# Reordered unit schedule per batch chunk, with two-chunk rings for embeddings and their transposes and row sums rebalanced over three engines

A Trainium2 kernel in raw Bass, reviewed for correctness before it was run.

## The reference

~~~python
import numpy as np
import jax
import jax.numpy as jnp
def _softmax(x, axis=-1):
    return jax.nn.softmax(x, axis=axis)
def _gelu(x):
    return jax.nn.gelu(x, approximate=True)
def _silu(x):
    return jax.nn.silu(x)
def _sigmoid(x):
    return jax.nn.sigmoid(x)
def _layernorm(x, axis=-1, eps=1e-05):
    m = jnp.mean(x, axis=axis, keepdims=True)
    v = jnp.var(x, axis=axis, keepdims=True)
    return (x - m) / jnp.sqrt(v + eps)
def _scatter_add(tgt, idx, src, axis=0):
    return tgt.at[idx].add(src)
def _segment_sum(src, seg, n):
    return jax.ops.segment_sum(src, seg, n)
kernel_name = 'mk_dlrm_tower_d1_rec_r8_cc7332'
def setup_inputs(seed: int=0):
    np.random.seed(seed)
    _w = jnp.asarray
    def _rec_inputs():
        import jax
        import jax.numpy as jnp
        _tk = jax.random.key(seed)
        dense_ctx = jax.random.normal(jax.random.fold_in(_tk, 190), (512, 16), jnp.float32)
        ids = jnp.stack([jax.random.randint(jax.random.fold_in(_tk, 200 + f), (512,), 0, v, jnp.int32) for f, v in enumerate([125000, 1000, 12500, 1000, 1250, 12500, 12500, 1000, 12500, 125000, 1250, 1250, 12500, 1250, 1000, 1000, 1250, 125000, 12500, 1000, 1000, 1250, 1250, 12500, 12500, 1250, 1000, 1000, 1000, 1000, 1250, 1000])], axis=1)
        tbl_0 = 0.05 * jax.random.normal(jax.random.fold_in(_tk, 500 + 0), (125000, 64), jnp.float32)
        tbl_1 = 0.05 * jax.random.normal(jax.random.fold_in(_tk, 500 + 1), (1000, 64), jnp.float32)
        tbl_2 = 0.05 * jax.random.normal(jax.random.fold_in(_tk, 500 + 2), (12500, 64), jnp.float32)
        tbl_3 = 0.05 * jax.random.normal(jax.random.fold_in(_tk, 500 + 3), (1000, 64), jnp.float32)
        tbl_4 = 0.05 * jax.random.normal(jax.random.fold_in(_tk, 500 + 4), (1250, 64), jnp.float32)
        tbl_5 = 0.05 * jax.random.normal(jax.random.fold_in(_tk, 500 + 5), (12500, 64), jnp.float32)
        tbl_6 = 0.05 * jax.random.normal(jax.random.fold_in(_tk, 500 + 6), (12500, 64), jnp.float32)
        tbl_7 = 0.05 * jax.random.normal(jax.random.fold_in(_tk, 500 + 7), (1000, 64), jnp.float32)
        tbl_8 = 0.05 * jax.random.normal(jax.random.fold_in(_tk, 500 + 8), (12500, 64), jnp.float32)
        tbl_9 = 0.05 * jax.random.normal(jax.random.fold_in(_tk, 500 + 9), (125000, 64), jnp.float32)
        tbl_10 = 0.05 * jax.random.normal(jax.random.fold_in(_tk, 500 + 10), (1250, 64), jnp.float32)
        tbl_11 = 0.05 * jax.random.normal(jax.random.fold_in(_tk, 500 + 11), (1250, 64), jnp.float32)
        tbl_12 = 0.05 * jax.random.normal(jax.random.fold_in(_tk, 500 + 12), (12500, 64), jnp.float32)
        tbl_13 = 0.05 * jax.random.normal(jax.random.fold_in(_tk, 500 + 13), (1250, 64), jnp.float32)
        tbl_14 = 0.05 * jax.random.normal(jax.random.fold_in(_tk, 500 + 14), (1000, 64), jnp.float32)
        tbl_15 = 0.05 * jax.random.normal(jax.random.fold_in(_tk, 500 + 15), (1000, 64), jnp.float32)
        tbl_16 = 0.05 * jax.random.normal(jax.random.fold_in(_tk, 500 + 16), (1250, 64), jnp.float32)
        tbl_17 = 0.05 * jax.random.normal(jax.random.fold_in(_tk, 500 + 17), (125000, 64), jnp.float32)
        tbl_18 = 0.05 * jax.random.normal(jax.random.fold_in(_tk, 500 + 18), (12500, 64), jnp.float32)
        tbl_19 = 0.05 * jax.random.normal(jax.random.fold_in(_tk, 500 + 19), (1000, 64), jnp.float32)
        tbl_20 = 0.05 * jax.random.normal(jax.random.fold_in(_tk, 500 + 20), (1000, 64), jnp.float32)
        tbl_21 = 0.05 * jax.random.normal(jax.random.fold_in(_tk, 500 + 21), (1250, 64), jnp.float32)
        tbl_22 = 0.05 * jax.random.normal(jax.random.fold_in(_tk, 500 + 22), (1250, 64), jnp.float32)
        tbl_23 = 0.05 * jax.random.normal(jax.random.fold_in(_tk, 500 + 23), (12500, 64), jnp.float32)
        tbl_24 = 0.05 * jax.random.normal(jax.random.fold_in(_tk, 500 + 24), (12500, 64), jnp.float32)
        tbl_25 = 0.05 * jax.random.normal(jax.random.fold_in(_tk, 500 + 25), (1250, 64), jnp.float32)
        tbl_26 = 0.05 * jax.random.normal(jax.random.fold_in(_tk, 500 + 26), (1000, 64), jnp.float32)
        tbl_27 = 0.05 * jax.random.normal(jax.random.fold_in(_tk, 500 + 27), (1000, 64), jnp.float32)
        tbl_28 = 0.05 * jax.random.normal(jax.random.fold_in(_tk, 500 + 28), (1000, 64), jnp.float32)
        tbl_29 = 0.05 * jax.random.normal(jax.random.fold_in(_tk, 500 + 29), (1000, 64), jnp.float32)
        tbl_30 = 0.05 * jax.random.normal(jax.random.fold_in(_tk, 500 + 30), (1250, 64), jnp.float32)
        tbl_31 = 0.05 * jax.random.normal(jax.random.fold_in(_tk, 500 + 31), (1000, 64), jnp.float32)
        _rk = jax.random.fold_in(_tk, 7)
        W_top1 = 0.0441942 * jax.random.normal(jax.random.fold_in(_tk, 801), (512, 512), jnp.float32)
        W_top2 = 0.0441942 * jax.random.normal(jax.random.fold_in(_tk, 802), (512, 256), jnp.float32)
        W_top3 = 0.0625 * jax.random.normal(jax.random.fold_in(_tk, 803), (256, 1), jnp.float32)
        b_top1 = jnp.zeros((512,), jnp.float32)
        b_top2 = jnp.zeros((256,), jnp.float32)
        return (dense_ctx, ids, tbl_0, tbl_1, tbl_2, tbl_3, tbl_4, tbl_5, tbl_6, tbl_7, tbl_8, tbl_9, tbl_10, tbl_11, tbl_12, tbl_13, tbl_14, tbl_15, tbl_16, tbl_17, tbl_18, tbl_19, tbl_20, tbl_21, tbl_22, tbl_23, tbl_24, tbl_25, tbl_26, tbl_27, tbl_28, tbl_29, tbl_30, tbl_31, W_top1, b_top1, W_top2, b_top2, W_top3)
    dense_ctx, ids, tbl_0, tbl_1, tbl_2, tbl_3, tbl_4, tbl_5, tbl_6, tbl_7, tbl_8, tbl_9, tbl_10, tbl_11, tbl_12, tbl_13, tbl_14, tbl_15, tbl_16, tbl_17, tbl_18, tbl_19, tbl_20, tbl_21, tbl_22, tbl_23, tbl_24, tbl_25, tbl_26, tbl_27, tbl_28, tbl_29, tbl_30, tbl_31, W_top1, b_top1, W_top2, b_top2, W_top3 = _rec_inputs()
    def _L0_rec_setup():
        import jax, jax.numpy as jnp
        import numpy as np
        FIELDS = 32
        EMBED = 64
        BATCH = 1024
        PAIR = FIELDS * (FIELDS - 1) // 2
        def _pair_ids(fields):
            pairs = np.array([(i, j) for i in range(fields - 1) for j in range(i + 1, fields)], dtype=np.int32)
            return (jnp.asarray(pairs[:, 0]), jnp.asarray(pairs[:, 1]))
        key = jax.random.key(seed)
        k1, k2 = jax.random.split(key)
        inputs = jax.random.normal(k1, (BATCH, FIELDS, EMBED), dtype=jnp.float32)
        w = 0.05 * jax.random.normal(k2, (PAIR, EMBED, EMBED), dtype=jnp.float32)
        return {'inputs': inputs, 'w': w}
    _L0_rec_all = _L0_rec_setup()
    _L0_rec_in = {k: v for k, v in _L0_rec_all.items() if k in ('w',)}
    del _L0_rec_all
    return {'dense_ctx': dense_ctx, 'ids': ids, 'tbl_0': tbl_0, 'tbl_1': tbl_1, 'tbl_2': tbl_2, 'tbl_3': tbl_3, 'tbl_4': tbl_4, 'tbl_5': tbl_5, 'tbl_6': tbl_6, 'tbl_7': tbl_7, 'tbl_8': tbl_8, 'tbl_9': tbl_9, 'tbl_10': tbl_10, 'tbl_11': tbl_11, 'tbl_12': tbl_12, 'tbl_13': tbl_13, 'tbl_14': tbl_14, 'tbl_15': tbl_15, 'tbl_16': tbl_16, 'tbl_17': tbl_17, 'tbl_18': tbl_18, 'tbl_19': tbl_19, 'tbl_20': tbl_20, 'tbl_21': tbl_21, 'tbl_22': tbl_22, 'tbl_23': tbl_23, 'tbl_24': tbl_24, 'tbl_25': tbl_25, 'tbl_26': tbl_26, 'tbl_27': tbl_27, 'tbl_28': tbl_28, 'tbl_29': tbl_29, 'tbl_30': tbl_30, 'tbl_31': tbl_31, 'W_top1': W_top1, 'b_top1': b_top1, 'W_top2': W_top2, 'b_top2': b_top2, 'W_top3': W_top3, 'L0_rec_w': _L0_rec_in['w']}
def reference(dense_ctx, ids, tbl_0, tbl_1, tbl_2, tbl_3, tbl_4, tbl_5, tbl_6, tbl_7, tbl_8, tbl_9, tbl_10, tbl_11, tbl_12, tbl_13, tbl_14, tbl_15, tbl_16, tbl_17, tbl_18, tbl_19, tbl_20, tbl_21, tbl_22, tbl_23, tbl_24, tbl_25, tbl_26, tbl_27, tbl_28, tbl_29, tbl_30, tbl_31, W_top1, b_top1, W_top2, b_top2, W_top3, L0_rec_w):
    import jax
    import jax.numpy as jnp
    def _L0_rec_ref(inputs, w):
        import jax, jax.numpy as jnp
        import numpy as np
        FIELDS = 32
        EMBED = 64
        BATCH = 1024
        PAIR = FIELDS * (FIELDS - 1) // 2
        def _pair_ids(fields):
            pairs = np.array([(i, j) for i in range(fields - 1) for j in range(i + 1, fields)], dtype=np.int32)
            return (jnp.asarray(pairs[:, 0]), jnp.asarray(pairs[:, 1]))
        ids_x, ids_y = _pair_ids(FIELDS)
        p = inputs[:, ids_x, :]
        q = inputs[:, ids_y, :]
        pw = jnp.einsum('bpi,pij->bpj', p, w)
        out = jnp.einsum('bpj,bpj->bp', pw, q)
        return out
    e = jnp.stack([tbl_0[ids[:, 0]], tbl_1[ids[:, 1]], tbl_2[ids[:, 2]], tbl_3[ids[:, 3]], tbl_4[ids[:, 4]], tbl_5[ids[:, 5]], tbl_6[ids[:, 6]], tbl_7[ids[:, 7]], tbl_8[ids[:, 8]], tbl_9[ids[:, 9]], tbl_10[ids[:, 10]], tbl_11[ids[:, 11]], tbl_12[ids[:, 12]], tbl_13[ids[:, 13]], tbl_14[ids[:, 14]], tbl_15[ids[:, 15]], tbl_16[ids[:, 16]], tbl_17[ids[:, 17]], tbl_18[ids[:, 18]], tbl_19[ids[:, 19]], tbl_20[ids[:, 20]], tbl_21[ids[:, 21]], tbl_22[ids[:, 22]], tbl_23[ids[:, 23]], tbl_24[ids[:, 24]], tbl_25[ids[:, 25]], tbl_26[ids[:, 26]], tbl_27[ids[:, 27]], tbl_28[ids[:, 28]], tbl_29[ids[:, 29]], tbl_30[ids[:, 30]], tbl_31[ids[:, 31]]], axis=1)
    z = _L0_rec_ref(e, L0_rec_w)
    z = z.reshape(z.shape[0], -1)
    h = jnp.concatenate([z, dense_ctx], axis=1)
    h = jnp.maximum(h @ W_top1 + b_top1, 0.0)
    h = jnp.maximum(h @ W_top2 + b_top2, 0.0)
    y = h @ W_top3
    return y
_drawn_inputs = setup_inputs
def setup_inputs(seed=0):
    import zlib
    import numpy as np
    out = dict(_drawn_inputs(seed))
    spreads = {'b_top1': (0.0, 0.1), 'b_top2': (0.0, 0.1)}
    factors = {'tbl_0': 6.385,
     'tbl_1': 6.276,
     'tbl_2': 6.088,
     'tbl_3': 6.251,
     'tbl_4': 4.962,
     'tbl_5': 6.122,
     'tbl_6': 5.944,
     'tbl_7': 5.289,
     'tbl_8': 5.962,
     'tbl_9': 5.735,
     'tbl_10': 6.242,
     'tbl_11': 5.129,
     'tbl_12': 5.207,
     'tbl_13': 5.271,
     'tbl_14': 5.662,
     'tbl_15': 5.547,
     'tbl_16': 5.424,
     'tbl_17': 6.175,
     'tbl_18': 5.146,
     'tbl_19': 5.368,
     'tbl_20': 5.792,
     'tbl_21': 5.583,
     'tbl_22': 5.76,
     'tbl_23': 6.19,
     'tbl_24': 6.027,
     'tbl_25': 5.515,
     'tbl_26': 5.587,
     'tbl_27': 6.062,
     'tbl_28': 5.813,
     'tbl_29': 5.884,
     'tbl_30': 5.893,
     'tbl_31': 5.97}
    for name, (base, spread) in spreads.items():
        noise = np.random.default_rng([zlib.crc32(name.encode()), seed]).standard_normal(out[name].shape)
        drawn = base * np.exp(spread * noise) if base else spread * noise
        out[name] = jnp.asarray(drawn.astype(out[name].dtype))
    for name, factor in factors.items():
        out[name] = (out[name] * factor).astype(out[name].dtype)
    return out
~~~

## The kernel before

This version passed the check below.

~~~python
from contextlib import ExitStack
import numpy as np
import concourse.bass as bass
from concourse import mybir
F32 = mybir.dt.float32
I32 = mybir.dt.int32
U32 = mybir.dt.uint32
ALU = mybir.AluOpType
ACT = mybir.ActivationFunctionType
AXIS = mybir.AxisListType
P = 128
FIELDS = 32
EMB = 64
BATCH = 512
BCH = BATCH // P
DENSE = 16
H1, H2 = 512, 256
N1, N2 = H1 // P, H2 // P
KP = FIELDS // 2
UNITS = []
for _j in range(KP // 4):
    for _k in range(4 * _j, 4 * _j + 4):
        UNITS += [("four", _k, 4 * _m) for _m in range(_j)]
        if _k % 4 >= 2:
            UNITS.append(("a" if _k % 4 == 2 else "b", _k, 4 * _j))
NU = len(UNITS)
NS = BCH * NU
TURNED = [2, 3, 4, 6, 9, 10, 11, 12, 15, 16, 19, 20, 21, 23, 24, 28]
SUMMED = [u for u in range(NU) if u not in TURNED]
NT, NA = len(TURNED), len(SUMMED)
ZCH = 4
ZA = 2
ZU = NA // ZA
Z_ORDER = [z for z in range(ZCH) if z != ZA - 1] + [ZA - 1]
assert NU == 32 and NT == 16 and all(UNITS[u][0] == "four" for u in TURNED)
assert ZCH * P == FIELDS * (FIELDS - 1) // 2 + DENSE
BY_VECTOR = [{0: 3, 4: 10, 5: 10, 7: 14, 10: 19, 12: 25, 13: 29}, {2: 6, 4: 9, 6: 12, 7: 17, 10: 19, 12: 22}, {1: 6, 4: 9, 5: 11, 8: 16, 10: 20, 12: 23, 14: 27}, {0: 4}]
BY_POOL = (2, 3, 4, 6, 7, 8, 9, 10, 11, 12, 15)
def step_a(a):
    return a // NA * NU + SUMMED[a % NA]
def step_b(b):
    return b // NT * NU + TURNED[b % NT]
def row_summer(b):
    if b // NT == BCH - 1 and b % NT in BY_POOL:
        return "pool"
    return "dve" if b % NT in BY_VECTOR[b // NT] else "act"
def rows_done(b, engine):
    return sum(row_summer(v) == engine for v in range(b + 1))
def slot_of(u, bank, slot):
    kind, k, m = UNITS[u]
    if kind == "four":
        return k, m + slot, False
    if kind == "a":
        d = m + 1 - bank
        return [(k, m, False), (k, m + 1, False), (k - 1, m, False), (d, d, True)][slot]
    d = m + 2 + bank
    return (d, d, True) if slot == 3 else (k, m + slot, False)
def z_row(u, bank, slot, r):
    if u in TURNED:
        b = TURNED.index(u)
        return (ZA + b // 8) * P + b % 8 * 16 + 8 * bank + 2 * slot + r
    a = SUMMED.index(u)
    return a // ZU * P + 32 * (2 * bank + slot % 2) + 2 * (2 * (a % ZU) + slot // 2) + r
UR = 3
PR = 6
RB = 6
SB = 4
WCH = 16
WU = NU // WCH
W_EARLY = 3
ROWS_LATE = 4
MULTS = {"four": 1, "a": 3, "b": 2}
def mults(t):
    return sum(MULTS[UNITS[v % NU][0]] for v in range(t + 1))
def first(c, k):
    return c * NU + next(u for u in range(NU) if any(k in slot_of(u, b, s)[:2] for b in range(2) for s in range(4)))
XN = [1, 4, 4, 4]
GROUPS = [(0, k, 1) for k in range(KP)] + [(c, k, XN[c]) for c in range(1, BCH) for k in range(0, KP, XN[c])]
NG = len(GROUPS)
AHEAD = [4, 3, 9, 9]
MLP_AT = {'z': 4, 'l1a': 7, 'l1b': 12, 'l2': 17, 'l3': 24}
USERS = [(max(-1, first(c, k) - AHEAD[c]), "x", g) for g, (c, k, _) in enumerate(GROUPS)]
USERS += [((c + 1) * NU + at, what, c) for c in range(BCH) for what, at in MLP_AT.items()
          if c < BCH - 1 or what != "l1b"]
USERS.sort(key=lambda v: (min(v[0], NS), v[1] != "x", v[0], v[2]))
TURNS = {t: [v[1:] for v in USERS if v[0] == t] for t in range(-1, NS)}
PLACE = {v[1:]: i for i, v in enumerate(USERS)}
GROUP_OF = {(c, k + i): g for g, (c, k, n) in enumerate(GROUPS) for i in range(n)}
SUMS_LATE = 3
SUMS = {min(NS, step_a(SB * i + SB - 1) + SUMS_LATE): i for i in range(BCH * NA // SB)}
def dlrm_tower(nc, tables, ids, w, dense, w1, b1, w2, b2, w3, ident, out):
    with ExitStack() as ctx:
        def sb(name, shape, dt=F32):
            return ctx.enter_context(nc.sbuf_tensor(name, shape, dt))
        def ps(name, shape):
            return ctx.enter_context(nc.psum_tensor(name, shape, F32))
        def sem(name):
            return ctx.enter_context(nc.semaphore(name))
        idx = sb("idx", [P, BCH, FIELDS], I32)
        identity = sb("identity", [P, P])
        emb = sb("emb", [P, BCH, FIELDS, EMB])
        eT = sb("eT", [P, KP, BATCH])
        ws = sb("ws", [P, NU, 4, P])
        prod = sb("prod", [P, PR, 2, 4, P])
        turned = sb("turned", [P, RB, 2 * 4 * 2, EMB])
        zB = sb("zB", [P, 2, NT * 16])
        select = sb("select", [P, 64])
        zT = sb("zT", [P, ZCH, BATCH])
        w1s = sb("w1s", [P, ZCH, H1])
        w2s = sb("w2s", [P, N1, H2])
        w3s = sb("w3s", [P, N2])
        b1s = sb("b1s", [P, N1])
        b2s = sb("b2s", [P, N2])
        h1 = sb("h1", [P, N1, P])
        h2 = sb("h2", [P, N2, P])
        y = sb("y", [1, BATCH])
        pu = ps("pu", [P, UR, 2, 4, P])
        pt = ps("pt", [P, 4, P])
        pz = ps("pz", [P, ZA, P])
        s_idx = sem("idx_in")
        s_ident = sem("identity_in")
        s_emb = [sem(f"emb_in{i}") for i in range(BCH * KP)]
        s_w = [sem(f"w_in{i}") for i in range(WCH)]
        s_dense = sem("dense_in")
        s_mlp = sem("mlp_in")
        zeroed = sem("select_zeroed")
        selected = sem("select_ready")
        xt_ready = sem("transposed")
        zt_ready = sem("z_transposed")
        pt_read = sem("pt_read")
        rows_act = sem("rows_by_scalar")
        rows_dve = sem("rows_by_vector")
        halved = sem("halved_by_gpsimd")
        rows_pool = sem("rows_by_gpsimd")
        u_ready = sem("u_ready")
        mult_done = sem("mult_done")
        sum_done = sem("sum_done")
        z_out = sem("z_in_sbuf")
        h1_ready = sem("h1_ready")
        h1_dve = sem("h1_by_vector")
        h2_ready = sem("h2_ready")
        h2_dve = sem("h2_by_vector")
        y_ready = sem("y_ready")
        stored = sem("stored")
        block = ctx.enter_context(nc.Block())
        last = BCH - 1
        Z_EARLY = step_a(last * NA + NA - ZU - 1) + 3
        def cols(c):
            return slice(c * P, (c + 1) * P)
        def by_vector(c, n, of):
            return c == last and n >= of // 2
        def l1_out(c, n):
            if c < last or n == 0:
                return pt[:, n, :]
            return pu[:, (NS + 1) % UR, 0, 0, :] if n == 1 else pu[:, NS % UR, n - 2, 0, :]
        def l2_out(c, n):
            return pu[:, (NS + 1) % UR, 1, 0, :] if by_vector(c, n, N2) else pt[:, n, :]
        @block.sync
        def _(sp):
            sp.dma_start(idx[:], ids).then_inc(s_idx, 16)
            sp.dma_start(identity[:], ident).then_inc(s_ident, 16)
            for i in range(WCH):
                if i >= W_EARLY:
                    sp.wait_ge(s_emb[i - W_EARLY], 16 * 2)
                sp.dma_start(ws[:, WU * i:WU * (i + 1), :, :], w[:, WU * i:WU * (i + 1), :, :]).then_inc(s_w[i], 16)
            sp.dma_start(zT[:, 0:ZA, :], dense).then_inc(s_dense, 16)
            sp.dma_start(w1s[:], w1).then_inc(s_mlp, 16)
            sp.dma_start(w2s[:], w2).then_inc(s_mlp, 16)
            sp.dma_start(w3s[:], w3).then_inc(s_mlp, 16)
            sp.dma_start(b1s[:], b1).then_inc(s_mlp, 16)
            sp.dma_start(b2s[:], b2).then_inc(s_mlp, 16)
            sp.wait_ge(pt_read, len(USERS))
            sp.dma_start(out, y[:]).then_inc(stored, 16)
            sp.wait_ge(stored, 16)
        @block.gpsimd
        def _(pool):
            pool.wait_ge(s_idx, 16)
            for c in range(BCH):
                for x in range(FIELDS):
                    if c:
                        pool.wait_ge(u_ready, (c - 1) * NU + x + 1)
                    nc.gpsimd.indirect_dma_start(
                        out=emb[:, c, x, :], out_offset=None, in_=tables[x],
                        in_offset=bass.IndirectOffsetOnAxis(ap=idx[:, c, x:x + 1].bitcast(U32), axis=0),
                    ).then_inc(s_emb[c * KP + x // 2], 16)
            for b in range(last * NT, BCH * NT):
                if row_summer(b) == "pool":
                    pool.wait_ge(mult_done, mults(step_b(b)))
                    pool.wait_ge(zt_ready, last - 1)
                    halves = rows_done(b - 1, "pool") * 5
                    t = turned[:, b % RB, :, :]
                    for i in range(5):
                        n = EMB >> i + 1
                        if i:
                            pool.wait_ge(halved, halves + i)
                        nc.gpsimd.tensor_tensor(t[:, :, 0:n], t[:, :, 0:n], t[:, :, n:2 * n], ALU.add).then_inc(halved, 1)
                    pool.wait_ge(halved, halves + 5)
                    z = zB[:, last % 2, b % NT * 16:b % NT * 16 + 16]
                    nc.gpsimd.tensor_tensor(z, t[:, :, 0], t[:, :, 1], ALU.add).then_inc(rows_pool, 1)
        @block.scalar
        def _(act):
            def copy_x(g):
                c, k, n = GROUPS[g]
                act.wait_ge(xt_ready, g + 1)
                nc.scalar.copy(eT[:, k:k + n, cols(c)], pt[:, 0:n, :]).then_inc(pt_read, 1)
            def row_sums(b):
                act.wait_ge(mult_done, mults(step_b(b)))
                if b >= 2 * NT:
                    act.wait_ge(zt_ready, b // NT - 1)
                for v in range(16):
                    t = turned[:, b % RB, v, :]
                    i = nc.scalar.activation(t, t, ACT.Copy, accum_out=zB[:, b // NT % 2, b % NT * 16 + v:b % NT * 16 + v + 1])
                i.then_inc(rows_act, 1)
            def copy_z(c):
                act.wait_ge(zt_ready, c + 1)
                nc.scalar.copy(zT[:, ZA:ZCH, cols(c)], pt[:, 0:ZCH - ZA, :]).then_inc(pt_read, 1)
            def layer1(c, half):
                act.wait_ge(h1_ready, 2 * c + half + 1)
                act.wait_ge(s_mlp, 16 * 5)
                if c:
                    act.wait_ge(h2_ready, c)
                for n in range(2 * half, 2 * half + 2):
                    i = nc.scalar.activation(h1[:, n, :], l1_out(c, n), ACT.Relu, bias=b1s[:, n:n + 1])
                i.then_inc(pt_read, 1)
            def layer2(c):
                act.wait_ge(h2_ready, c + 1)
                if c:
                    act.wait_ge(y_ready, c)
                for n in range(N2):
                    if not by_vector(c, n, N2):
                        i = nc.scalar.activation(h2[:, n, :], l2_out(c, n), ACT.Relu, bias=b2s[:, n:n + 1])
                i.then_inc(pt_read, 1)
            def layer3(c):
                act.wait_ge(y_ready, c + 1)
                nc.scalar.copy(y[:, cols(c)], pt[0:1, 0, :]).then_inc(pt_read, 1)
            def through_pt(what, v):
                if what == "x":
                    copy_x(v)
                elif what == "z":
                    copy_z(v)
                elif what == "l1a":
                    layer1(v, 0)
                elif what == "l1b":
                    layer1(v, 1)
                elif what == "l2":
                    layer2(v)
                else:
                    layer3(v)
            for t in range(-1, NS + ROWS_LATE):
                for user in TURNS.get(t, ()):
                    through_pt(*user)
                for b in range(BCH * NT):
                    if step_b(b) == t - ROWS_LATE and row_summer(b) == "act":
                        row_sums(b)
            copy_z(last)
            layer1(last, 0)
            layer2(last)
            layer3(last)
        @block.vector
        def _(dve):
            nc.vector.memset(select[:], 0.0).then_inc(zeroed, 1)
            dve.wait_ge(zeroed, 1)
            nc.vector.memset(select[0:EMB, 30:31], 1.0).then_inc(selected, 1)
            nc.vector.memset(select[EMB:P, 31:32], 1.0).then_inc(selected, 1)
            def multiply(t):
                c, i = divmod(t, NU)
                kind, k, m = UNITS[i]
                u = pu[:, t % UR, :, :, :]
                dve.wait_ge(u_ready, t + 1)
                if i in TURNED:
                    b = c * NT + TURNED.index(i)
                    if b >= RB:
                        dve.wait_ge(rows_act, rows_done(b - RB, "act"))
                        dve.wait_ge(rows_dve, rows_done(b - RB, "dve"))
                        if rows_done(b - RB, "pool"):
                            dve.wait_ge(rows_pool, rows_done(b - RB, "pool"))
                    for f in range(m, m + 4):
                        dve.wait_ge(s_emb[c * KP + f], 16 * 2)
                    e = emb[:, c:c + 1, 2 * m:2 * m + 8, :].rearrange("p o f i -> p o (f i)").broadcast_to([P, 2, 4 * P])
                    nc.vector.tensor_tensor(turned[:, b % RB, :, :].rearrange("p (x f) i -> p x (f i)", x=2),
                                            u.rearrange("p x s i -> p x (s i)"), e, ALU.mult).then_inc(mult_done, 1)
                    return
                a = c * NA + SUMMED.index(i)
                p = prod[:, a % PR, :, :, :]
                dve.wait_ge(pt_read, PLACE["x", GROUP_OF[c, k]] + 1)
                if a >= PR:
                    dve.wait_ge(sum_done, a - PR + 1)
                def part(banks, slots, m0, m1):
                    e = eT[:, m0:m1, cols(c)].rearrange("p (o s) b -> p o s b", o=1)
                    e = e.broadcast_to([P, banks.stop - banks.start, slots.stop - slots.start, P])
                    nc.vector.tensor_tensor(p[:, banks, slots, :], u[:, banks, slots, :], e,
                                            ALU.mult).then_inc(mult_done, 1)
                if kind == "four":
                    part(slice(0, 2), slice(0, 4), m, m + 4)
                elif kind == "a":
                    part(slice(0, 2), slice(0, 2), m, m + 2)
                    part(slice(0, 1), slice(2, 4), m, m + 2)
                    part(slice(1, 2), slice(2, 4), m, m + 1)
                else:
                    part(slice(0, 2), slice(0, 3), m, m + 3)
                    nc.vector.tensor_tensor(p[:, :, 3, :], u[:, :, 3, :], eT[:, m + 2:m + 4, cols(c)],
                                            ALU.mult).then_inc(mult_done, 1)
            def row_sums(b):
                dve.wait_ge(mult_done, mults(step_b(b)))
                if b >= 2 * NT:
                    dve.wait_ge(zt_ready, b // NT - 1)
                nc.vector.tensor_reduce(zB[:, b // NT % 2, b % NT * 16:b % NT * 16 + 16], turned[:, b % RB, :, :],
                                        axis=AXIS.X, op=ALU.add).then_inc(rows_dve, 1)
            def z_rows(c, z0, z1):
                dve.wait_ge(s_dense, 16)
                dve.wait_ge(sum_done, c * NA + z1 * ZU)
                nc.vector.tensor_tensor(zT[:, z0:z1, cols(c)], pz[:, z0:z1, :], zT[:, z0:z1, cols(c)],
                                        ALU.add).then_inc(z_out, 1)
            for t in range(NS):
                multiply(t)
                for b in range(BCH * NT):
                    if row_summer(b) == "dve" and t == b // NT * NU + BY_VECTOR[b // NT][b % NT]:
                        row_sums(b)
                if t > NU and t % NU == 3:
                    z_rows(t // NU - 1, 0, ZA)
                if t == Z_EARLY:
                    z_rows(last, 0, ZA - 1)
            z_rows(last, ZA - 1, ZA)
            dve.wait_ge(h1_ready, 2 * BCH)
            for n in range(N1 // 2, N1):
                nc.vector.tensor_scalar(h1[:, n, :], l1_out(last, n), b1s[:, n:n + 1], 0.0, ALU.add,
                                        ALU.max).then_inc(h1_dve, 1)
            dve.wait_ge(h2_ready, BCH)
            for n in range(N2 // 2, N2):
                nc.vector.tensor_scalar(h2[:, n, :], l2_out(last, n), b2s[:, n:n + 1], 0.0, ALU.add,
                                        ALU.max).then_inc(h2_dve, 1)
        @block.tensor
        def _(pe):
            def pt_free(what, v):
                if PLACE[what, v]:
                    pe.wait_ge(pt_read, PLACE[what, v])
            def transpose_x(g):
                c, k, n = GROUPS[g]
                pt_free("x", g)
                for i in range(n):
                    pe.wait_ge(s_emb[c * KP + k + i], 16 * 2)
                    mm = nc.tensor.transpose(pt[:, i, :], emb[:, c, 2 * (k + i):2 * (k + i) + 2, :].rearrange("p f e -> p (f e)"),
                                             identity[:])
                mm.then_inc(xt_ready, 1)
            def transpose_z(c):
                pt_free("z", c)
                pe.wait_ge(rows_act, rows_done(c * NT + NT - 1, "act"))
                pe.wait_ge(rows_dve, rows_done(c * NT + NT - 1, "dve"))
                if c == last:
                    pe.wait_ge(rows_pool, rows_done(c * NT + NT - 1, "pool"))
                for i in range(ZCH - ZA):
                    mm = nc.tensor.transpose(pt[:, i, :], zB[:, c % 2, i * P:(i + 1) * P], identity[:])
                mm.then_inc(zt_ready, 1)
            def products(t):
                c, u = divmod(t, NU)
                if c == 0 and u % WU == 0:
                    pe.wait_ge(s_w[u // WU], 16)
                pe.wait_ge(pt_read, PLACE["x", GROUP_OF[c, UNITS[u][1]]] + 1)
                if t >= UR:
                    pe.wait_ge(mult_done, mults(t - UR))
                if u in TURNED:
                    for bank in range(2):
                        rows = slice(EMB * bank, EMB * (bank + 1))
                        i = nc.tensor.matmul(pu[:, t % UR, bank, :, :], eT[rows, UNITS[u][1], cols(c)], ws[rows, u, :, :],
                                             start=True, stop=True)
                    i.then_inc(u_ready, 1)
                    return
                for slot in range(4):
                    for bank in range(2):
                        k = slot_of(u, bank, slot)[0]
                        rows = slice(EMB * bank, EMB * (bank + 1))
                        i = nc.tensor.matmul(pu[:, t % UR, bank, slot, :], ws[rows, u, slot, :], eT[rows, k, cols(c)],
                                             start=True, stop=True)
                i.then_inc(u_ready, 1)
            def sums(a):
                c, i = divmod(a, NA)
                pe.wait_ge(mult_done, mults(step_a(a)))
                if i == 0 and c:
                    pe.wait_ge(z_out, c)
                if c == last and i == NA - ZU:
                    pe.wait_ge(z_out, BCH)
                for turn in range(2):
                    q = 2 * (i % ZU) + turn
                    for bank in range(2):
                        for v in range(2):
                            g = 2 * bank + v
                            mm = nc.tensor.matmul(pz[32 * g:32 * g + 32, i // ZU, :], select[:, 30 - 2 * q:62 - 2 * q],
                                                  prod[:, a % PR, bank, 2 * turn + v, :], start=(q == 0), stop=(q == 15))
                mm.then_inc(sum_done, 1)
            def layer1(c, ns, zs):
                for n in ns:
                    for z in zs:
                        i = nc.tensor.matmul(l1_out(c, n), w1s[:, z, n * P:(n + 1) * P], zT[:, z, cols(c)],
                                             start=(z == Z_ORDER[0]), stop=(z == Z_ORDER[-1]))
                    if z == Z_ORDER[-1] and n % 2:
                        i.then_inc(h1_ready, 1)
            def layer2(c):
                for n in range(N2):
                    for i in range(N1):
                        if by_vector(c, i, N1):
                            pe.wait_ge(h1_dve, i - 1)
                        else:
                            pe.wait_ge(pt_read, PLACE["l1a" if i < 2 else "l1b", c] + 1)
                        mm = nc.tensor.matmul(l2_out(c, n), w2s[:, i, n * P:(n + 1) * P], h1[:, i, :],
                                              start=(i == 0), stop=(i == N1 - 1))
                mm.then_inc(h2_ready, 1)
            def layer3(c):
                for i in range(N2):
                    if by_vector(c, i, N2):
                        pe.wait_ge(h2_dve, i)
                    else:
                        pe.wait_ge(pt_read, PLACE["l2", c] + 1)
                    mm = nc.tensor.matmul(pt[0:1, 0, :], w3s[:, i:i + 1], h2[:, i, :], start=(i == 0), stop=(i == N2 - 1))
                mm.then_inc(y_ready, 1)
            def through_pt(what, v):
                if what == "x":
                    transpose_x(v)
                elif what == "z":
                    transpose_z(v)
                elif what == "l1a":
                    pt_free("l1a", v)
                    pe.wait_ge(s_mlp, 16 * 5)
                    pe.wait_ge(z_out, v + 1)
                    layer1(v, (0, 1), Z_ORDER)
                elif what == "l1b":
                    pt_free("l1b", v)
                    layer1(v, (2, 3), Z_ORDER)
                elif what == "l2":
                    pt_free("l2", v)
                    layer2(v)
                else:
                    pt_free("l3", v)
                    layer3(v)
            def sums_of(i):
                for a in range(SB * i, SB * i + SB):
                    sums(a)
            pe.wait_ge(s_ident, 16)
            pe.wait_ge(selected, 2)
            for user in TURNS[-1]:
                through_pt(*user)
            for t in range(NS):
                products(t)
                for user in TURNS[t]:
                    through_pt(*user)
                if t in SUMS:
                    sums_of(SUMS[t])
            transpose_z(last)
            pe.wait_ge(z_out, BCH)
            pt_free("l1a", last)
            pe.wait_ge(mult_done, mults(NS - 2))
            layer1(last, range(N1), Z_ORDER[:-1])
            sums_of(BCH * NA // SB - 1)
            pe.wait_ge(z_out, BCH + 1)
            layer1(last, range(N1), Z_ORDER[-1:])
            through_pt("l2", last)
            through_pt("l3", last)
def kernel(**inputs):
    import concourse.bacc as bacc
    from concourse.bass_utils import run_bass_kernel_spmd
    w = np.asarray(inputs["L0_rec_w"])
    pair = {}
    for i in range(FIELDS - 1):
        for j in range(i + 1, FIELDS):
            pair[i, j] = len(pair)
    w_blocks = np.zeros((2, EMB, NU, 4, 2, EMB), np.float32)
    rows = np.zeros(ZCH * P, np.int64)
    dense_rows = []
    for u in range(NU):
        for slot in range(4):
            for bank in range(2):
                k, m, same = slot_of(u, bank, slot)
                for r in range(2):
                    row = z_row(u, bank, slot, r)
                    if same and r == bank:
                        rows[row] = len(pair) + len(dense_rows)
                        dense_rows.append(row)
                        continue
                    fields = (2 * k, 2 * k + 1) if same else (2 * m + r, 2 * k + bank)
                    block = w[pair[fields]]
                    w_blocks[bank, :, u, slot, r, :] = block if same and bank == 0 else block.T
                    rows[row] = pair[fields]
    w1 = np.asarray(inputs["W_top1"])[rows].reshape(ZCH, P, H1).transpose(1, 0, 2)
    dense = np.zeros((ZA * P, BATCH), np.float32)
    dense[dense_rows] = np.asarray(inputs["dense_ctx"]).T
    dense = dense.reshape(ZA, P, BATCH).transpose(1, 0, 2)
    arrays = {
        "ids": np.asarray(inputs["ids"]).reshape(BCH, P, FIELDS).transpose(1, 0, 2),
        "w": w_blocks.reshape(P, NU, 4, P),
        "dense": dense,
        "w1": w1,
        "b1": np.asarray(inputs["b_top1"]).reshape(N1, P).T,
        "w2": np.asarray(inputs["W_top2"]).reshape(N1, P, H2).transpose(1, 0, 2),
        "b2": np.asarray(inputs["b_top2"]).reshape(N2, P).T,
        "w3": np.asarray(inputs["W_top3"]).reshape(N2, P).T,
        "ident": np.eye(P, dtype=np.float32),
    }
    for f in range(FIELDS):
        arrays[f"tbl_{f}"] = np.asarray(inputs[f"tbl_{f}"])
    arrays = {f"in_{k}": np.ascontiguousarray(v) for k, v in arrays.items()}
    nc = bacc.Bacc("TRN2", target_bir_lowering=False, num_devices=1)
    aps = {k[3:]: nc.dram_tensor(k, v.shape, mybir.dt.from_np(v.dtype), kind="ExternalInput").ap()
           for k, v in arrays.items()}
    out = nc.dram_tensor("out_y", (BATCH, 1), F32, kind="ExternalOutput").ap()
    dlrm_tower(nc, [aps[f"tbl_{f}"] for f in range(FIELDS)], aps["ids"], aps["w"], aps["dense"],
               aps["w1"], aps["b1"], aps["w2"], aps["b2"], aps["w3"], aps["ident"],
               out.rearrange("b o -> o b"))
    r = run_bass_kernel_spmd(nc, [arrays], core_ids=[0])
    return r.results[0]["out_y"]
~~~

## The change

The change gives each batch chunk its own interleaving of turned and summed units (`TURN_AT`, `ORDER`, `STEP`), and derives the placement of transposes, sums and z evacuation from that order. `emb` and `eT` shrink to two-chunk rings, which pays for deeper `prod` and `turned` rings. GPSIMD now takes row sums of chunk 2 between its gathers as well as some of chunk 3. Weights load one unit at a time, and the last z transpose moves inside the main loop.

~~~diff
--- before.py
+++ after.py
@@ -24,25 +24,32 @@
         if _k % 4 >= 2:
             UNITS.append(("a" if _k % 4 == 2 else "b", _k, 4 * _j))
 NU = len(UNITS)
 NS = BCH * NU
-TURNED = [2, 3, 4, 6, 9, 10, 11, 12, 15, 16, 19, 20, 21, 23, 24, 28]
+TURNED = [2, 3, 4, 6, 8, 9, 10, 11, 13, 16, 18, 19, 20, 25, 28, 30]
 SUMMED = [u for u in range(NU) if u not in TURNED]
 NT, NA = len(TURNED), len(SUMMED)
 ZCH = 4
 ZA = 2
 ZU = NA // ZA
 Z_ORDER = [z for z in range(ZCH) if z != ZA - 1] + [ZA - 1]
 assert NU == 32 and NT == 16 and all(UNITS[u][0] == "four" for u in TURNED)
 assert ZCH * P == FIELDS * (FIELDS - 1) // 2 + DENSE
-BY_VECTOR = [{0: 3, 4: 10, 5: 10, 7: 14, 10: 19, 12: 25, 13: 29}, {2: 6, 4: 9, 6: 12, 7: 17, 10: 19, 12: 22}, {1: 6, 4: 9, 5: 11, 8: 16, 10: 20, 12: 23, 14: 27}, {0: 4}]
-BY_POOL = (2, 3, 4, 6, 7, 8, 9, 10, 11, 12, 15)
+TURN_AT = [TURNED, [0, 2, 6, 7, 8, 11, 12, 15, 16, 17, 19, 21, 22, 25, 27, 28], [2, 4, 5, 7, 9, 10, 12, 14, 15, 16, 18, 20, 22, 24, 25, 27], [0, 2, 4, 7, 8, 9, 10, 12, 13, 14, 15, 18, 19, 24, 25, 27]]
+ORDER = []
+for _c in range(BCH):
+    _b, _a = iter(TURNED), iter(SUMMED)
+    ORDER += [next(_b) if _i in TURN_AT[_c] else next(_a) for _i in range(NU)]
+STEP = {(_t // NU, _u): _t for _t, _u in enumerate(ORDER)}
+BY_VECTOR = [{0: 3, 4: 8, 5: 11, 7: 15, 10: 19, 12: 22, 13: 29, 14: 31}, {4: 11, 5: 12, 8: 19, 9: 22, 13: 26}, {0: 7, 2: 9, 5: 13, 11: 25}, {5: 17, 11: 20}]
+BY_POOL = [(), (), (7, 9, 10, 15), (1, 6, 8, 10, 14)]
+POOL_LATE = 1
 def step_a(a):
-    return a // NA * NU + SUMMED[a % NA]
+    return STEP[a // NA, SUMMED[a % NA]]
 def step_b(b):
-    return b // NT * NU + TURNED[b % NT]
+    return STEP[b // NT, TURNED[b % NT]]
 def row_summer(b):
-    if b // NT == BCH - 1 and b % NT in BY_POOL:
+    if b % NT in BY_POOL[b // NT]:
         return "pool"
     return "dve" if b % NT in BY_VECTOR[b // NT] else "act"
 def rows_done(b, engine):
     return sum(row_summer(v) == engine for v in range(b + 1))
@@ -61,34 +68,44 @@
         return (ZA + b // 8) * P + b % 8 * 16 + 8 * bank + 2 * slot + r
     a = SUMMED.index(u)
     return a // ZU * P + 32 * (2 * bank + slot % 2) + 2 * (2 * (a % ZU) + slot // 2) + r
 UR = 3
-PR = 6
-RB = 6
-SB = 4
-WCH = 16
-WU = NU // WCH
-W_EARLY = 3
+PR = 8
+RB = 8
+EC = 2
+W_AT_ONCE = 4
+W_LAG = 1
 ROWS_LATE = 4
 MULTS = {"four": 1, "a": 3, "b": 2}
 def mults(t):
-    return sum(MULTS[UNITS[v % NU][0]] for v in range(t + 1))
+    return sum(MULTS[UNITS[u][0]] for u in ORDER[:t + 1])
 def first(c, k):
-    return c * NU + next(u for u in range(NU) if any(k in slot_of(u, b, s)[:2] for b in range(2) for s in range(4)))
-XN = [1, 4, 4, 4]
+    return min(STEP[c, u] for u in range(NU) if any(k in slot_of(u, b, s)[:2] for b in range(2) for s in range(4)))
+XN = [1, 4, 4, 2]
 GROUPS = [(0, k, 1) for k in range(KP)] + [(c, k, XN[c]) for c in range(1, BCH) for k in range(0, KP, XN[c])]
 NG = len(GROUPS)
-AHEAD = [4, 3, 9, 9]
-MLP_AT = {'z': 4, 'l1a': 7, 'l1b': 12, 'l2': 17, 'l3': 24}
-USERS = [(max(-1, first(c, k) - AHEAD[c]), "x", g) for g, (c, k, _) in enumerate(GROUPS)]
-USERS += [((c + 1) * NU + at, what, c) for c in range(BCH) for what, at in MLP_AT.items()
-          if c < BCH - 1 or what != "l1b"]
-USERS.sort(key=lambda v: (min(v[0], NS), v[1] != "x", v[0], v[2]))
+AHEAD = [2, 2, 3, 9]
+MLP_AT = {'z': 10, 'l1a': 12, 'l1b': 18, 'l2': 21, 'l3': 24}
+Z_LAST = 30
+USERS = [(max(-1, min(first(c, k + i) for i in range(n)) - AHEAD[c]), "x", g) for g, (c, k, n) in enumerate(GROUPS)]
+USERS += [((c + 1) * NU + at, what, c) for c in range(BCH - 1) for what, at in MLP_AT.items()]
+USERS += [((BCH - 1) * NU + Z_LAST, "z", BCH - 1)] + [(NS, what, BCH - 1) for what in ("l1a", "l2", "l3")]
+USERS.sort(key=lambda v: (v[0], v[1] != "x", v[2]))
 TURNS = {t: [v[1:] for v in USERS if v[0] == t] for t in range(-1, NS)}
 PLACE = {v[1:]: i for i, v in enumerate(USERS)}
 GROUP_OF = {(c, k + i): g for g, (c, k, n) in enumerate(GROUPS) for i in range(n)}
-SUMS_LATE = 3
-SUMS = {min(NS, step_a(SB * i + SB - 1) + SUMS_LATE): i for i in range(BCH * NA // SB)}
+SUMS_AT = [(1, 6, 12, 20, 25), (2, 13, 22, 27), (4, 9, 25, 27), (1, 2, 8, 21, 26, 29)]
+SUMS_LATE = 2
+def z_part(a):
+    return a // NA + (a >= BCH * NA - ZU)
+SUMS, _a = {}, 0
+for _t in range(NS):
+    if _t % NU in SUMS_AT[_t // NU]:
+        SUMS[_t] = [a for a in range(_a, BCH * NA) if step_a(a) <= _t - SUMS_LATE and z_part(a) == z_part(_a)]
+        _a += len(SUMS[_t])
+SUMS[NS] = list(range(_a, BCH * NA))
+Z_OUT = [1 + min(t for t in SUMS if (c + 1) * NA - 1 in SUMS[t]) for c in range(BCH - 1)]
+Z_EARLY = 1 + min(t for t in SUMS if BCH * NA - ZU - 1 in SUMS[t])
 def dlrm_tower(nc, tables, ids, w, dense, w1, b1, w2, b2, w3, ident, out):
     with ExitStack() as ctx:
         def sb(name, shape, dt=F32):
             return ctx.enter_context(nc.sbuf_tensor(name, shape, dt))
@@ -97,10 +114,10 @@
         def sem(name):
             return ctx.enter_context(nc.semaphore(name))
         idx = sb("idx", [P, BCH, FIELDS], I32)
         identity = sb("identity", [P, P])
-        emb = sb("emb", [P, BCH, FIELDS, EMB])
-        eT = sb("eT", [P, KP, BATCH])
+        emb = sb("emb", [P, EC, FIELDS, EMB])
+        eT = sb("eT", [P, KP, EC * P])
         ws = sb("ws", [P, NU, 4, P])
         prod = sb("prod", [P, PR, 2, 4, P])
         turned = sb("turned", [P, RB, 2 * 4 * 2, EMB])
         zB = sb("zB", [P, 2, NT * 16])
@@ -119,9 +136,9 @@
         pz = ps("pz", [P, ZA, P])
         s_idx = sem("idx_in")
         s_ident = sem("identity_in")
         s_emb = [sem(f"emb_in{i}") for i in range(BCH * KP)]
-        s_w = [sem(f"w_in{i}") for i in range(WCH)]
+        s_w = [sem(f"w_in{i}") for i in range(NU)]
         s_dense = sem("dense_in")
         s_mlp = sem("mlp_in")
         zeroed = sem("select_zeroed")
         selected = sem("select_ready")
@@ -143,11 +160,12 @@
         y_ready = sem("y_ready")
         stored = sem("stored")
         block = ctx.enter_context(nc.Block())
         last = BCH - 1
-        Z_EARLY = step_a(last * NA + NA - ZU - 1) + 3
         def cols(c):
             return slice(c * P, (c + 1) * P)
+        def ecols(c):
+            return slice(c % EC * P, (c % EC + 1) * P)
         def by_vector(c, n, of):
             return c == last and n >= of // 2
         def l1_out(c, n):
             if c < last or n == 0:
@@ -158,12 +176,13 @@
         @block.sync
         def _(sp):
             sp.dma_start(idx[:], ids).then_inc(s_idx, 16)
             sp.dma_start(identity[:], ident).then_inc(s_ident, 16)
-            for i in range(WCH):
-                if i >= W_EARLY:
-                    sp.wait_ge(s_emb[i - W_EARLY], 16 * 2)
-                sp.dma_start(ws[:, WU * i:WU * (i + 1), :, :], w[:, WU * i:WU * (i + 1), :, :]).then_inc(s_w[i], 16)
+            for u in range(NU):
+                if u >= W_AT_ONCE:
+                    sp.wait_ge(s_emb[(u - W_AT_ONCE) // 2 + W_LAG], 16 * 2)
+                sp.dma_start(ws[:, u, :, :], w[:, u, :, :]).then_inc(s_w[u], 16)
+            sp.wait_ge(s_emb[KP - 1], 16 * 2)
             sp.dma_start(zT[:, 0:ZA, :], dense).then_inc(s_dense, 16)
             sp.dma_start(w1s[:], w1).then_inc(s_mlp, 16)
             sp.dma_start(w2s[:], w2).then_inc(s_mlp, 16)
             sp.dma_start(w3s[:], w3).then_inc(s_mlp, 16)
@@ -173,37 +192,47 @@
             sp.dma_start(out, y[:]).then_inc(stored, 16)
             sp.wait_ge(stored, 16)
         @block.gpsimd
         def _(pool):
+            def row_sums(b):
+                pool.wait_ge(mult_done, mults(step_b(b)))
+                if b >= 2 * NT:
+                    pool.wait_ge(zt_ready, b // NT - 1)
+                halves = rows_done(b - 1, "pool") * 5
+                t = turned[:, b % RB, :, :]
+                for i in range(5):
+                    n = EMB >> i + 1
+                    if i:
+                        pool.wait_ge(halved, halves + i)
+                    nc.gpsimd.tensor_tensor(t[:, :, 0:n], t[:, :, 0:n], t[:, :, n:2 * n], ALU.add).then_inc(halved, 1)
+                pool.wait_ge(halved, halves + 5)
+                z = zB[:, b // NT % 2, b % NT * 16:b % NT * 16 + 16]
+                nc.gpsimd.tensor_tensor(z, t[:, :, 0], t[:, :, 1], ALU.add).then_inc(rows_pool, 1)
             pool.wait_ge(s_idx, 16)
             for c in range(BCH):
                 for x in range(FIELDS):
                     if c:
                         pool.wait_ge(u_ready, (c - 1) * NU + x + 1)
+                    if c >= EC and x == 0:
+                        pool.wait_ge(mult_done, mults((c - EC + 1) * NU - 1))
                     nc.gpsimd.indirect_dma_start(
-                        out=emb[:, c, x, :], out_offset=None, in_=tables[x],
+                        out=emb[:, c % EC, x, :], out_offset=None, in_=tables[x],
                         in_offset=bass.IndirectOffsetOnAxis(ap=idx[:, c, x:x + 1].bitcast(U32), axis=0),
                     ).then_inc(s_emb[c * KP + x // 2], 16)
+                    for b in range((c - 1) * NT, c * NT):
+                        if c and row_summer(b) == "pool" and min(step_b(b) % NU + POOL_LATE, FIELDS - 1) == x:
+                            row_sums(b)
             for b in range(last * NT, BCH * NT):
                 if row_summer(b) == "pool":
-                    pool.wait_ge(mult_done, mults(step_b(b)))
-                    pool.wait_ge(zt_ready, last - 1)
-                    halves = rows_done(b - 1, "pool") * 5
-                    t = turned[:, b % RB, :, :]
-                    for i in range(5):
-                        n = EMB >> i + 1
-                        if i:
-                            pool.wait_ge(halved, halves + i)
-                        nc.gpsimd.tensor_tensor(t[:, :, 0:n], t[:, :, 0:n], t[:, :, n:2 * n], ALU.add).then_inc(halved, 1)
-                    pool.wait_ge(halved, halves + 5)
-                    z = zB[:, last % 2, b % NT * 16:b % NT * 16 + 16]
-                    nc.gpsimd.tensor_tensor(z, t[:, :, 0], t[:, :, 1], ALU.add).then_inc(rows_pool, 1)
+                    row_sums(b)
         @block.scalar
         def _(act):
             def copy_x(g):
                 c, k, n = GROUPS[g]
                 act.wait_ge(xt_ready, g + 1)
-                nc.scalar.copy(eT[:, k:k + n, cols(c)], pt[:, 0:n, :]).then_inc(pt_read, 1)
+                if c >= EC:
+                    act.wait_ge(mult_done, mults((c - EC + 1) * NU - 1))
+                nc.scalar.copy(eT[:, k:k + n, ecols(c)], pt[:, 0:n, :]).then_inc(pt_read, 1)
             def row_sums(b):
                 act.wait_ge(mult_done, mults(step_b(b)))
                 if b >= 2 * NT:
                     act.wait_ge(zt_ready, b // NT - 1)
@@ -245,15 +274,14 @@
                 elif what == "l2":
                     layer2(v)
                 else:
                     layer3(v)
-            for t in range(-1, NS + ROWS_LATE):
+            for t in range(-1, NS):
                 for user in TURNS.get(t, ()):
                     through_pt(*user)
                 for b in range(BCH * NT):
-                    if step_b(b) == t - ROWS_LATE and row_summer(b) == "act":
+                    if t == min(step_b(b) + ROWS_LATE, NS - NU + Z_LAST - 1) and row_summer(b) == "act":
                         row_sums(b)
-            copy_z(last)
             layer1(last, 0)
             layer2(last)
             layer3(last)
         @block.vector
@@ -262,9 +290,9 @@
             dve.wait_ge(zeroed, 1)
             nc.vector.memset(select[0:EMB, 30:31], 1.0).then_inc(selected, 1)
             nc.vector.memset(select[EMB:P, 31:32], 1.0).then_inc(selected, 1)
             def multiply(t):
-                c, i = divmod(t, NU)
+                c, i = t // NU, ORDER[t]
                 kind, k, m = UNITS[i]
                 u = pu[:, t % UR, :, :, :]
                 dve.wait_ge(u_ready, t + 1)
                 if i in TURNED:
@@ -275,9 +303,9 @@
                         if rows_done(b - RB, "pool"):
                             dve.wait_ge(rows_pool, rows_done(b - RB, "pool"))
                     for f in range(m, m + 4):
                         dve.wait_ge(s_emb[c * KP + f], 16 * 2)
-                    e = emb[:, c:c + 1, 2 * m:2 * m + 8, :].rearrange("p o f i -> p o (f i)").broadcast_to([P, 2, 4 * P])
+                    e = emb[:, c % EC:c % EC + 1, 2 * m:2 * m + 8, :].rearrange("p o f i -> p o (f i)").broadcast_to([P, 2, 4 * P])
                     nc.vector.tensor_tensor(turned[:, b % RB, :, :].rearrange("p (x f) i -> p x (f i)", x=2),
                                             u.rearrange("p x s i -> p x (s i)"), e, ALU.mult).then_inc(mult_done, 1)
                     return
                 a = c * NA + SUMMED.index(i)
@@ -285,9 +313,9 @@
                 dve.wait_ge(pt_read, PLACE["x", GROUP_OF[c, k]] + 1)
                 if a >= PR:
                     dve.wait_ge(sum_done, a - PR + 1)
                 def part(banks, slots, m0, m1):
-                    e = eT[:, m0:m1, cols(c)].rearrange("p (o s) b -> p o s b", o=1)
+                    e = eT[:, m0:m1, ecols(c)].rearrange("p (o s) b -> p o s b", o=1)
                     e = e.broadcast_to([P, banks.stop - banks.start, slots.stop - slots.start, P])
                     nc.vector.tensor_tensor(p[:, banks, slots, :], u[:, banks, slots, :], e,
                                             ALU.mult).then_inc(mult_done, 1)
                 if kind == "four":
@@ -297,9 +325,9 @@
                     part(slice(0, 1), slice(2, 4), m, m + 2)
                     part(slice(1, 2), slice(2, 4), m, m + 1)
                 else:
                     part(slice(0, 2), slice(0, 3), m, m + 3)
-                    nc.vector.tensor_tensor(p[:, :, 3, :], u[:, :, 3, :], eT[:, m + 2:m + 4, cols(c)],
+                    nc.vector.tensor_tensor(p[:, :, 3, :], u[:, :, 3, :], eT[:, m + 2:m + 4, ecols(c)],
                                             ALU.mult).then_inc(mult_done, 1)
             def row_sums(b):
                 dve.wait_ge(mult_done, mults(step_b(b)))
                 if b >= 2 * NT:
@@ -313,12 +341,12 @@
                                         ALU.add).then_inc(z_out, 1)
             for t in range(NS):
                 multiply(t)
                 for b in range(BCH * NT):
-                    if row_summer(b) == "dve" and t == b // NT * NU + BY_VECTOR[b // NT][b % NT]:
+                    if row_summer(b) == "dve" and t == max(step_b(b), b // NT * NU + BY_VECTOR[b // NT][b % NT]):
                         row_sums(b)
-                if t > NU and t % NU == 3:
-                    z_rows(t // NU - 1, 0, ZA)
+                if t in Z_OUT:
+                    z_rows(Z_OUT.index(t), 0, ZA)
                 if t == Z_EARLY:
                     z_rows(last, 0, ZA - 1)
             z_rows(last, ZA - 1, ZA)
             dve.wait_ge(h1_ready, 2 * BCH)
@@ -338,39 +366,39 @@
                 c, k, n = GROUPS[g]
                 pt_free("x", g)
                 for i in range(n):
                     pe.wait_ge(s_emb[c * KP + k + i], 16 * 2)
-                    mm = nc.tensor.transpose(pt[:, i, :], emb[:, c, 2 * (k + i):2 * (k + i) + 2, :].rearrange("p f e -> p (f e)"),
+                    mm = nc.tensor.transpose(pt[:, i, :], emb[:, c % EC, 2 * (k + i):2 * (k + i) + 2, :].rearrange("p f e -> p (f e)"),
                                              identity[:])
                 mm.then_inc(xt_ready, 1)
             def transpose_z(c):
                 pt_free("z", c)
                 pe.wait_ge(rows_act, rows_done(c * NT + NT - 1, "act"))
                 pe.wait_ge(rows_dve, rows_done(c * NT + NT - 1, "dve"))
-                if c == last:
+                if rows_done(c * NT + NT - 1, "pool"):
                     pe.wait_ge(rows_pool, rows_done(c * NT + NT - 1, "pool"))
                 for i in range(ZCH - ZA):
                     mm = nc.tensor.transpose(pt[:, i, :], zB[:, c % 2, i * P:(i + 1) * P], identity[:])
                 mm.then_inc(zt_ready, 1)
             def products(t):
-                c, u = divmod(t, NU)
-                if c == 0 and u % WU == 0:
-                    pe.wait_ge(s_w[u // WU], 16)
+                c, u = t // NU, ORDER[t]
+                if c == 0:
+                    pe.wait_ge(s_w[u], 16)
                 pe.wait_ge(pt_read, PLACE["x", GROUP_OF[c, UNITS[u][1]]] + 1)
                 if t >= UR:
                     pe.wait_ge(mult_done, mults(t - UR))
                 if u in TURNED:
                     for bank in range(2):
                         rows = slice(EMB * bank, EMB * (bank + 1))
-                        i = nc.tensor.matmul(pu[:, t % UR, bank, :, :], eT[rows, UNITS[u][1], cols(c)], ws[rows, u, :, :],
+                        i = nc.tensor.matmul(pu[:, t % UR, bank, :, :], eT[rows, UNITS[u][1], ecols(c)], ws[rows, u, :, :],
                                              start=True, stop=True)
                     i.then_inc(u_ready, 1)
                     return
                 for slot in range(4):
                     for bank in range(2):
                         k = slot_of(u, bank, slot)[0]
                         rows = slice(EMB * bank, EMB * (bank + 1))
-                        i = nc.tensor.matmul(pu[:, t % UR, bank, slot, :], ws[rows, u, slot, :], eT[rows, k, cols(c)],
+                        i = nc.tensor.matmul(pu[:, t % UR, bank, slot, :], ws[rows, u, slot, :], eT[rows, k, ecols(c)],
                                              start=True, stop=True)
                 i.then_inc(u_ready, 1)
             def sums(a):
                 c, i = divmod(a, NA)
@@ -430,27 +458,24 @@
                     layer2(v)
                 else:
                     pt_free("l3", v)
                     layer3(v)
-            def sums_of(i):
-                for a in range(SB * i, SB * i + SB):
-                    sums(a)
             pe.wait_ge(s_ident, 16)
             pe.wait_ge(selected, 2)
             for user in TURNS[-1]:
                 through_pt(*user)
             for t in range(NS):
                 products(t)
                 for user in TURNS[t]:
                     through_pt(*user)
-                if t in SUMS:
-                    sums_of(SUMS[t])
-            transpose_z(last)
+                for a in SUMS.get(t, ()):
+                    sums(a)
             pe.wait_ge(z_out, BCH)
             pt_free("l1a", last)
             pe.wait_ge(mult_done, mults(NS - 2))
-            layer1(last, range(N1), Z_ORDER[:-1])
-            sums_of(BCH * NA // SB - 1)
+            layer1(last, (0, 2, 3, 1), Z_ORDER[:-1])
+            for a in SUMS[NS]:
+                sums(a)
             pe.wait_ge(z_out, BCH + 1)
             layer1(last, range(N1), Z_ORDER[-1:])
             through_pt("l2", last)
             through_pt("l3", last)
~~~

## The check

The check is the build for the chip, then a run in the instruction-level simulator with its race detector on. The run must end, and the outputs must be finite and agree with the reference within bounds. The ways it can end:

A. it passes
B. a data race: two accesses to the same memory (SBUF, PSUM or DRAM) that nothing orders, a PSUM bank conflict among them
C. a semaphore race: a wait that different increments can meet, or an increment or clear that is not ordered with a wait and can change what the wait sees
D. deadlock or hang: instructions wait on each other for ever, whether the build finds the cycle, the simulator stops, or the run times out
E. NaN or inf turns up in an output or on the way
F. wrong values: finite, but they differ from the reference by more than the check allows
G. a read of memory that was never written or still holds another tile's data, or an access out of bounds
H. the build refuses the kernel: no space, an operand or instruction that the hardware rules do not allow, or a check of the builder such as low-precision accumulation
I. the chip stops the program with an error

## The review, before the run

**`emb` ring (EC = 2).** The riskiest reuse is a gather for chunk c landing in chunk c-2's slot.
- The pool waits `mult_done` at `mults((c - EC + 1) * NU - 1)`, which is mults(31) for c=2 and mults(63) for c=3. This covers the vector's reads.
- PE transposes of chunk c-2 precede products of chunk c-1, and the pool also waits `u_ready` at `(c - 1) * NU + x + 1`. Safe.

**`eT` ring.** `copy_x` has the same `mult_done` wait for c >= EC. The multiplies waited `u_ready`, so PE's reads of the old chunk are finished too. Every `eT` access now uses `ecols`. `zT` and `y` keep `cols` and their full width.

**Transpose order.** `copy_x` waits `xt_ready >= g + 1`, so groups must run in order of g.
- Chunk 0 runs at t=-1 (four groups),0,1,2,4,6,8,10,13,16,19,22,26.
- Chunk 1 runs at 30,30,38,48 and chunk 2 at 61,63,69,79.
- Chunk 3 runs at 87,87,87,91,95,98,102,111.
- All are monotone and ties sort by g. Each precedes its first use; for example k=4 of chunk 1 is used at t=32.
- Gathers arrive in time: the t=111 group needs `u_ready` 96.

**`prod` ring (PR = 8).** Multiply a needs sums(a-8). The batches from `SUMS` are a0-1 at t=6, 2-3 at 12, 4-7 at 20, 8-10 at 25, 11-15 at 34, 16-21 at 45, 22-25 at 54, 26-27 at 59, 28-31 at 68, 32-35 at 73, 36-42 at 89, 43-47 at 97, 48-51 at 104, 52-54 at 117, 55 at 122, 56-59 at 125, and 60-63 at the end. Tight cases:
- a19 at t=37 needs a11 (34).
- a44 at 92 needs a36 (89).
- a63 at 127 needs a55 (122).

No cycle. Empty batches at t=1, 91 and 98 are harmless.

**`pz`.** `Z_OUT` is 35, 69, 98 and `Z_EARLY` is 123. The next first sums fall at 45, 73, 104 and 125, each behind a `z_out` wait. `z_part` stops a batch from crossing the boundary at a=56. The l1a steps at 44, 76 and 108 follow the matching `z_out`.

**`turned` ring (RB = 8).**
- Vector rows run at 3,8,11,15,19,22,29,31, then 43,44,51,54,58, then 71,73,77,89, then 113,116. They are in order of b and each precedes multiply b+8.
- Pool rows 39,41,42,47 run at x=15,17,19,28. The reuse multiplies are at t=91,98,100,108.
- ScalarE rows run at step+4, capped at 125, still in order. The pool and vector sets do not overlap.
- `halves` counts five increments per pool row across both chunks.

**`zB`.** Writers of chunks 2 and 3 wait `zt_ready` 1 and 2. `transpose_z` waits all three row counters; the pool totals are 4 and 9. Chunk 2's last pool row needs `u_ready` 93 and the transpose is at 106. The final transpose at 126 follows ScalarE's rows at 125.

**`pt` and the tail.** PE and ScalarE walk the same `USERS` order. The three NS entries stay l1a, l2, l3 by stable sort, and `pt_read` reaches `len(USERS)`. In the tail, layer 1 uses `pt`, `pu` slot 0 bank 0 and `pu` slot 2 banks 0 and 1. The wait on `mults(NS - 2)` frees steps 125 and 126, and step 127 sits in slot 1. Open accumulations are in separate banks, so the zero-region rule of the Trainium skill's "PSUM — Partial Sum Buffer" page is respected. `h1_ready` still totals 8.

**Weights.** `(u - W_AT_ONCE) // 2 + W_LAG` peaks at 14, inside chunk 0's 16 semaphores. Each chunk-0 product waits its own `s_w[u]`.

**Space and layout.** SBUF is about 188 KiB per partition, less than before. PSUM is unchanged at eight banks. Semaphores number about 120, of the 256 on the core, of which some are reserved. `TURNED` holds 16 "four" units, so the assert holds. Host rows use the same `TURNED` and `SUMMED` indices, which do not depend on step order, so numerics are unaffected.

**Least trust:** the hand-tuned placements (`SUMS_AT`, `BY_VECTOR`, `AHEAD`), where one late entry would deadlock a ring. None was found.

Chances: A 0.90, B 0.03, C 0.01, D 0.03, E 0.002, F 0.01, G 0.006, H 0.011, I 0.001.
Forecast: A.

## The result

The version passed the check. It also gave the right result on a Trainium2 chip.

## Which parts matter

Each of these was run through the same check:

- the change without its part at lines 177 to 249 (from `pool.wait_ge(s_idx, 16)`) of the kernel before: was refused by the build ("IndexError: index 2 for dimension 1 is out of range [0, 2) for [128, 2, 32, 64]. Note bass does not support negative indexing. /   line 519, in kernel: dlrm_tower(nc, [aps[f"tbl_{f}"] for f in range(FIELDS)], aps["ids"], aps["w"], aps["dense"], /   line 194, in dlrm_tower: @block.gpsimd")

## Why

The version passed the check, race detector included, and gave the right result on a Trainium2 chip. The places below carried the most risk.

**The `emb` ring.** With `EC = 2`, chunk 2's gathers land where chunk 0 lay. The pool's `pool.wait_ge(mult_done, mults((c - EC + 1) * NU - 1))` waits for `mults(31)` at c=2 and `mults(63)` at c=3, so every vector read of the old rows has ended. The PE's transposes of the old chunk come earlier in PE order than the products whose `u_ready` the pool also waits for. Every access to `emb` had to move to `c % EC` together. The run without the pool and scalar part left a gather at `emb[:, c, x, :]`, and the build refused it with "index 2 for dimension 1 is out of range [0, 2)". That run stopped in the build, so it says nothing about the waits.

**The `eT` ring.** `copy_x` carries the same wait for `c >= EC`. Each multiply waits for `u_ready`, so a finished multiply also means the matmuls of that step have read `eT`. Without it the order would still reach `copy_x` through `xt_ready`: the PE transposes chunk c after its gathers have landed, and the pool issues those after the same `mult_done` wait (not run).

**Batches of sums and `pz`.** `sums(a)` waits for `z_out` at the start of chunks 1 to 3, and at a=56. `SUMS` cuts a batch where `z_part` changes, and the cut bites twice.
- At t=68, a=32 and a=33 (steps 64 and 65) are old enough but are held back to t=73.
- At t=122, a=56 to 58 are held back to t=125.

Without the first cut, the PE would stand in the t=68 batch waiting for `z_out` 2. The vector engine gives that after `multiply(69)`, which needs `products(69)`, and the PE issues that after the batch. That would be a deadlock (not run).

**Pool row sums among the gathers.** Rows b=39, 41, 42 and 47 follow gathers x=15, 17, 19 and 28 of chunk 3. Row 39 frees the `turned` slot that b=47 takes in `multiply(91)`. Had the pool kept all its rows until after the last gather, gather x=30 would wait for `u_ready` 95, which comes from `products(94)`. That waits for `mults(91)`, and `multiply(91)` would wait for row 39, still behind the gather (not run).

**Last z transpose.** `transpose_z(last)` runs at t=126. ScalarE's row b=63 is formed at step 123, and `ROWS_LATE` alone would place it at t=127, after the `copy_z` that waits for `zt_ready`. The cap in `min(step_b(b) + ROWS_LATE, NS - NU + Z_LAST - 1)` puts it at 125. Without the cap the PE would wait for `rows_act` and ScalarE for `zt_ready` (not run).

**Rings of eight.** Multiply a needs sums a-8. Tight pairs are a=19 at t=37 against a=11 at t=34, and a=44 at t=92 against a=36 at t=89. In the `turned` ring, each vector row sum comes before `multiply` of b+8 in vector order, for example b=20 at 43 and b=28 at 54.

**The tail.** `layer1(last, (0, 2, 3, 1), Z_ORDER[:-1])` opens four groups in `pt`, bank 0 of `pu` slot 0 and both banks of `pu` slot 2. `mults(NS - 2)` frees steps 125 and 126, which held slots 2 and 0. The skill's page "PSUM — Partial Sum Buffer" says a group's first matmul clears the bits of its whole bank on the quadrants it writes, so four banks keep the partial sums apart.

**Not settled.** No run that got past the build dropped a wait or moved a placement, so the deadlocks named above rest on the code alone. No timing is shown, so the gain from the new schedule is open.

## On a chip

On the chip the semaphore pieces of two gathers that share one `s_emb` can arrive in any order. The skill's page "DMA: Bandwidth & Descriptors" says only the full count proves that the data landed, and the code waits for `16 * 2`, the full count of both. One right result on a chip is shown; how many runs lie behind it is not.

## The review in hindsight

The forecast was right. What decided it was working the schedule tables into step numbers: the order of transposes by group, the `SUMS` batches against `prod` reuse, and each row sum against the multiply eight rows later. The numbers hold when counted again.

The `emb` and `eT` steps also named the right orderings, `mult_done` for the vector's reads and `u_ready` for the PE's.

One gap is real though harmless. The review says `z_part` "stops a batch from crossing the boundary at a=56". The same filter also holds a=32 and a=33 out of the batch at t=68, where the wait for `z_out` 2 would otherwise have closed a cycle. Likewise "capped at 125" is stated without saying that b=63 would fall at t=127, behind `copy_z`, without the cap. Both were places where a cycle was one expression away.

## What to carry to other kernels

When a schedule is moved into hand-written tables, expand every table into step numbers and check each ring reuse against the program order of every engine that uses the ring, not only against semaphore counts. Look first at batches that contain a wait, and ask whether the increment comes from work that the batch itself holds up. When a buffer becomes a ring, every index must change together: here one part left at the old index was refused by the build. The added reuse waits are a separate matter that such a refusal does not test.
